# Attention block with residual, then quantised SiLU-gated feed-forward with residual

A Trainium2 kernel in raw Bass, and a series of changes to it. Each change is traced through the code, then its result is given.

The kernel projects context and layer-normalised `x` to keys, values and queries, runs softmax attention over 64 steps, adds the result to `y`, and applies a second layer norm and a gated feed-forward whose activations are quantised to 16 bits. Operands are split into fp16 upper and lower parts, and each product takes three matmuls per chunk, accumulated in a PSUM bank. One large `arena` in SBUF is reused by overlapping views from phase to phase. The tensor, scalar, vector and Pool engines and the DMA queue each run their own program, and counted semaphores alone order them. For every quantised activation tensor the vector engine collects extremes in `stats`, Pool (the tensor engine for the first tensor) spreads them over the partitions, and `quantiser` derives scale and bias.

## The inputs

The reference program's inputs, by name, type and shape:

~~~text
x: float32 [8, 128, 512]
ctx_4096: float32 [8, 128, 512]
L0_xattn_Wq: float32 [512, 4096]
L0_xattn_Wk: float32 [512, 512]
L0_xattn_Wv: float32 [512, 512]
L0_xattn_Wo: float32 [4096, 512]
L0_ffn_w_gate: float32 [1376, 512]
L0_ffn_w_up: float32 [1376, 512]
L0_ffn_w_down: float32 [512, 1376]
~~~

## The kernel

This version passes the check below. Parts that the changes do not touch are left out, as marked.

~~~python
from contextlib import ExitStack
import concourse.bass as bass
from concourse import mybir
F32 = mybir.dt.float32
F16 = mybir.dt.float16
I32 = mybir.dt.int32
ALU = mybir.AluOpType
ACT = mybir.ActivationFunctionType
AX = mybir.AxisListType
P = 128
B, T, H = 8, 128, 512
TOK = B * T
HC = H // P
NG, GH, D = 4, 8, 128
FF = 1376
FT = -(-FF // P)
BLK = 32
QUADS = 16
UNITS = 3 * FT
X_SCALE = 2.0 ** 6
W_SCALE = 2.0 ** 10
QKV_SCALE = 2.0 ** 6
P_SCALE = 2.0 ** 12
PROJ_OUT = QKV_SCALE / (X_SCALE * W_SCALE)
HEAD_OUT = QKV_SCALE / (P_SCALE * QKV_SCALE)
WO_OUT = 1.0 / (QKV_SCALE * W_SCALE)
SCORE = float(D) ** -0.5 / QKV_SCALE ** 2
QMAX = 65535.0
ROUND1 = 1.5 * 2.0 ** 23
SIG_STEPS = 65536.0
WMAX = 7.0
KB = 256
AHEAD = 2
Q_AHEAD = 6
STEPS = NG * QUADS
LATE = STEPS - Q_AHEAD
CAP = QMAX + 0.5 - 2.0 ** -6
SIG_TOP = 11.090339630053647
LOWEST = ((0, 4), (4, 8), (8, FT))
XQ_PIECES = [(0, 0, 256), (0, 256, 512)] + [(c, 0, 512) for c in range(1, HC)] + [(c, 512, 1024) for c in range(HC)]
OQ_PIECES = [(0, 0, 2), (0, 2, 5), (0, 5, FT)] + [(b, *span) for b in range(1, B) for span in ((0, 5), (5, FT))]
X2_AT = {60: (0, 1), 61: (2, 3), 62: (4, 5), 63: (6,)}
EXT_AT = {51: 0, 53: 1, 55: 2, 57: 3, 61: 4, 62: 5, 63: 6}
EARLY = 4
SLOT_OF = (5, 9, 13, 25)
WO_AT = (1, 2, 3, 4, 5, 6, 13, 14)
WQ_AT = (7, 8, 8, 9, 10, 10, 11, 11)
def units_at(t, stage):
    n = t - stage
    return (EARLY + n // 2,) if n >= 0 and n % 2 == 0 and EARLY + n // 2 < UNITS else ()
def units_in(slot, stage):
    return tuple(v for v, s in enumerate(SLOT_OF) if s + stage == slot)
def wo_at(t):
    g, k = t // QUADS, t % QUADS
    return tuple((g + 1) * GH + j for j in range(GH) if WO_AT[j] == k and g < NG - 1)
def wq_at(t):
    g, k = t // QUADS, t % QUADS
    return tuple((g + 1) * GH + j for j in range(GH) if WQ_AT[j] == k and g < NG - 1)
def build(nc, x, ctx_t, wq, wk, wv, wo, w_units, w_ready, out):
    stack = ExitStack()
    with stack:
        arena = stack.enter_context(nc.sbuf_tensor("arena", [P, 204 * KB], F32))
        def f32(kb, n):
            return arena[:, kb * KB:kb * KB + n]
        def f16(kb, n):
            return arena[:, kb * KB:kb * KB + n // 2].bitcast(F16)
        def small(name, shape, dt=F32):
            return stack.enter_context(nc.sbuf_tensor(name, shape, dt))
        def sem(name):
            return stack.enter_context(nc.semaphore(name))
# ... lines 71 to 77 left out
        p_16 = f16(0, 4096).rearrange("p (b r n) -> p b r n", b=2, r=2)
        pt_s = f16(8, 4096).rearrange("p (b r c t) -> p b r c t", b=2, r=2, c=2)
        o_s = f16(168, 1024).rearrange("p (r t) -> p r t", r=2)
        wq_raw = f32(170, 1024).rearrange("p (s c n) -> p s c n", s=2, c=HC)
        wo_raw = f32(174, 1024).rearrange("p (s n) -> p s n", s=2)
        f_raw = f32(178, 512)
        f_w = f32(180, 1024).rearrange("p (s n) -> p s n", s=2)
        f_out = f16(184, 2048).rearrange("p (s r n) -> p s r n", s=2, r=2)
        y = f32(188, 4096).rearrange("p (b h) -> p b h", b=B)
        ctx_raw = f32(144, 4096).rearrange("p (c t) -> p c t", c=HC)
        xln = f32(144, 4096).rearrange("p (b h) -> p b h", b=B)
        wkv_raw = f32(96, 4096).rearrange("p (m c n) -> p m c n", m=2, c=HC)
        wkv_s = f16(128, 8192).rearrange("p (m r c n) -> p m r c n", m=2, r=2, c=HC)
        wgu = f16(16, 2 * FT * 1024).rearrange("p (u r n) -> p u r n", u=2 * FT, r=2)
        xln2 = f32(112, 4096).rearrange("p (b h) -> p b h", b=B)
        x2t = f32(80, 4096).rearrange("p (c t) -> p c t", c=HC)
        xq = f16(0, 8192).rearrange("p (r c t) -> p r c t", r=2, c=HC)
        up = f32(60, FT * TOK).rearrange("p (t n) -> p t n", t=FT)
        gate = f32(104, FT * TOK).rearrange("p (t n) -> p t n", t=FT)
        oq = f16(104, 2 * FT * TOK).rearrange("p (r t n) -> p r t n", r=2, t=FT)
        wd_s = f16(148, FT * 1024).rearrange("p (u r n) -> p u r n", u=FT, r=2)
        ones = f32(178, P)
        sig = f32(170, 4096).rearrange("p (s n) -> p s n", s=4)
        x2t_i, up_i, gate_i, sig_i = (a.bitcast(I32) for a in (x2t, up, gate, sig))
        ident = small("ident", [P, P])
        warm = small("warm", [P, 512], F16)
        nraw = small("nraw", [P, 4])
        nmax = small("nmax", [P, 4])
        psums = small("psums", [P, 2, 4])
        rsum = small("rsum", [P, 2, 4])
        mhalf = small("mhalf", [P, B])
        bn = small("bn", [P, B, 6])
        mv = small("mv", [P, B, 2])
        veps = small("veps", [P, B])
        rstd = small("rstd", [P, B])
        amax = small("amax", [P, 2, 16])
        wscale = small("wscale", [P, 2, 16])
        winv = small("winv", [P, 2, 16])
        stats = small("stats", [P, 5, 2, 2 * FT + 1])
        x_worst = small("x_worst", [P, 4])
        top = small("top", [P, 4])
        spare = small("spare", [P, 1])
        top_i = top[:, :].bitcast(I32)
        y_ext = small("y_ext", [P, B, 2])
        worst = small("worst", [P, 2])
        worst_all = small("worst_all", [P, 2])
        qc = small("qc", [P, 5, 12])
        QX, QG, QU, QP, QO = range(5)
        psum = stack.enter_context(nc.psum_tensor("bank", [P, 8, 512], F32))
        banks = [psum[:, i, :] for i in range(8)]
        SC, OB, YB, QB, WB = 0, 4, 5, 6, 7
        def UP_BANK(n):
            return (4 + n) % 8
        ctx_loaded = [sem(f"ctx_loaded{c}") for c in range(HC + 1)]
        wk_loaded = [sem(f"wk_loaded{c}") for c in range(HC)]
# ... lines 133 to 177 left out
        def _(sp):
            for c in range(HC):
                sp.dma_start(wkv_raw[:, 0, c], wk_d[:, c]).then_inc(wk_loaded[c], 16)
                sp.dma_start(ctx_raw[:, c, 0:512], ctx_d[:, c, 0:512]).then_inc(ctx_loaded[c], 16)
            sp.dma_start(ctx_raw[:, :, 512:TOK], ctx_d[:, :, 512:TOK]).then_inc(ctx_loaded[HC], 16)
            sp.dma_start(wkv_raw[:, 1], wv_d).then_inc(wv_loaded, 16)
            sp.dma_start(y, x_d).then_inc(x_loaded, 16)
            def load_wq(n):
                if n >= 2:
                    sp.wait_ge(wq_lo, n - 1)
                sp.dma_start(wq_raw[:, n % 2], wq_d[:, :, n * D:(n + 1) * D]).then_inc(wq_loaded[n % 2], 16)
            def load_wo(n):
                if n >= 2:
                    sp.wait_ge(wo_lo, n - 1)
                sp.dma_start(wo_raw[:, n % 2], wo[n * D:(n + 1) * D, :]).then_inc(wo_loaded[n % 2], 16)
            def load_unit(v):
                if v >= 1:
                    sp.wait_ge(w_norm, v)
                sp.dma_start(f_raw, units_d[:, v, :]).then_inc(f_loaded, 16)
            def store_unit(v):
                sp.wait_ge(w_lo, v + 1)
                sp.dma_start(ready_d[:, v, :], f_out[:, v % 2].rearrange("p r n -> p (r n)")).then_inc(w_stored[v % 2], 16)
            def turn_p(t):
                sp.wait_ge(p_lo, t + 1)
                sp.dma_start_transpose(pt_s[:, t % 2].rearrange("p r c (h t) -> p (r c h) t", h=4),
                                       p_16[:, t % 2].rearrange("p r n -> p (r n)")).then_inc(pt_loaded[t % 2], 16)
            def load_turned(dst, u, loaded):
                sp.dma_start_transpose(dst.rearrange("p r (c n) -> p (r c) n", n=P), w_ready[u]).then_inc(loaded, 16)
# ... lines 206 to 259 left out
            def three(bank, a, b, chunks, start=True, stop=True):
                last = None
                for c in range(chunks):
                    for n, (i, j) in enumerate(((0, 0), (0, 1), (1, 0))):
                        last = nc.tensor.matmul(bank, a(i, c), b(j, c), start=start and c == 0 and n == 0,
                                                stop=stop and c == chunks - 1 and n == 2)
                return last
            def k_tile(slot, n, half, g):
                pe.wait_ge(kv_free, n)
                three(banks[g][:, :], lambda r, c: wkv_s[:, 0, r, c, g * D:(g + 1) * D],
                      lambda r, c: src_t[:, slot, r, c, half * 512:(half + 1) * 512], HC).then_inc(kv_mm, 1)
            def v_tile(slot, n, tile, j):
                pe.wait_ge(kv_free, n)
                three(banks[j][:, :], lambda r, c: src_t[:, slot, r, c, tile * P:(tile + 1) * P],
                      lambda r, c: wkv_s[:, 1, r, c, :], HC).then_inc(kv_mm, 1)
            def transpose_x(b):
                pe.wait_ge(ln_out, b + 1)
                pe.wait_ge(xt_free, b + 1)
                for c in range(HC):
                    mm = nc.tensor.transpose(banks[4 + b % 4][:, c * P:(c + 1) * P], xln[:, b, c * P:(c + 1) * P], ident[:, :])
                mm.then_inc(xt_mm, 1)
            def keep_warm(n):
                for _ in range(n):
                    nc.tensor.matmul(banks[OB][:, :], warm[:, 0:P], warm[:, :], start=True, stop=True)
# ... lines 284 to 310 left out
            def q_head(f, i):
                h, pair = 2 * (f % 4) + i, f % QUADS // 4
                return three(banks[QB + f % 2][:, i * 256:i * 256 + 256],
                             lambda r, c: wq_s[:, r, c, h * D:(h + 1) * D],
                             lambda r, c: src_t[:, 5, r, c, pair * 256:(pair + 1) * 256], HC)
            def q_first(f):
                if f % QUADS < 4:
                    pe.wait_ge(wq_lo, f // QUADS * GH + 2 * (f % QUADS) + 2)
                if f >= 2:
                    pe.wait_ge(q_lo, f - 1)
                q_head(f, 0)
            def q_second(f):
                q_head(f, 1).then_inc(q_mm, 1)
# ... lines 324 to 366 left out
            def transpose_x2(b):
                pe.wait_ge(ln2_out, b + 1)
                if b >= 2:
                    pe.wait_ge(x2_copied, b - 1)
                for c in range(HC):
                    mm = nc.tensor.transpose(banks[QB + b % 2][:, c * P:(c + 1) * P], xln2[:, b, c * P:(c + 1) * P], ident[:, :])
                mm.then_inc(x2_mm, 1)
            def x_value_tile(i):
                if i >= 2:
                    pe.wait_ge(kv_free, 27 + i)
                three(banks[OB + i % 2][:, :], lambda r, c: src_t[:, 5, r, c, i * P:(i + 1) * P],
                      lambda r, c: wkv_s[:, 1, r, c, :], HC).then_inc(kv_mm, 1)
# ... lines 379 to 416 left out
            def ffn_part(m, th, t, c, bank):
                for n, (i, j) in enumerate(((0, 0), (0, 1), (1, 0))):
                    mm = nc.tensor.matmul(banks[bank][:, :], wgu[:, m * FT + t, i, c * P:(c + 1) * P],
                                          xq[:, j, c, th * 512:(th + 1) * 512],
                                          start=c == 0 and n == 0, stop=c == HC - 1 and n == 2)
                return mm
            def gate_tiles(th, first):
                for t in range(first, FT):
                    pe.wait_ge(g_free, th * FT + t + 1)
                    for c in range(HC):
                        mm = ffn_part(0, th, t, c, t % 4)
                    mm.then_inc(g_mm, 1)
# ... lines 429 to 488 left out
        def _(act):
            def hi(dst, src, scale):
                return nc.scalar.activation(dst, src, ACT.Copy, scale=scale)
            def wq_upper(n):
                act.wait_ge(wq_loaded[n % 2], 16 * (n // 2 + 1))
                hi(wq_s[:, 0, :, n % GH * D:(n % GH + 1) * D], wq_raw[:, n % 2], W_SCALE).then_inc(wq_hi, 1)
            def wo_upper(n):
                act.wait_ge(wo_loaded[n % 2], 16 * (n // 2 + 1))
                hi(wo_s[:, n // GH % 2, 0, n % GH, :], wo_raw[:, n % 2], W_SCALE).then_inc(wo_hi, 1)
            def unit_hi(v):
                act.wait_ge(w_dq, v + 1)
                if v >= 2:
                    act.wait_ge(w_stored[v % 2], 16 * (v // 2))
                hi(f_out[:, v % 2, 0], f_w[:, v % 2], W_SCALE).then_inc(w_hi, 1)
            def k_hi(n, src, half, g, bank):
                act.wait_ge(kv_mm, n)
                at = half * 512 + src * TOK
                hi(kv[:, 1 + g, 0, at:at + 512], banks[bank][:, :], PROJ_OUT).then_inc(kv_hi, 1)
            def v_hi(n, col, bank):
                act.wait_ge(kv_mm, n)
                hi(kv[:, 1:5, 2, col:col + P], banks[bank][:, :].rearrange("p (g d) -> p g d", g=NG), PROJ_OUT).then_inc(kv_hi, 1)
            def xt_upper(b):
                act.wait_ge(xt_mm, b + 1)
                hi(src_t[:, 5, 0, :, b * P:(b + 1) * P], banks[4 + b % 4][:, :].rearrange("p (c t) -> p c t", c=HC),
                   X_SCALE).then_inc(xt_hi, 1)
            def q_upper(f):
                act.wait_ge(q_mm, f + 1)
                head = 2 * (f % 4)
                hi(q_s[:, f // 4 % 2, 0, head:head + 2, :], banks[QB + f % 2][:, :].rearrange("p (h t) -> p h t", h=2),
                   PROJ_OUT).then_inc(q_hi, 1)
            def exps(t):
                if t >= 2:
                    act.wait_ge(p_lo, t - 1)
                act.wait_ge(max_out, t + 1)
                for hh in range(4):
                    bank = banks[SC + 2 * (t % 2) + hh // 2]
                    nc.scalar.activation(p_s[:, t % 2, :, hh, :],
                                         bank[:, (hh % 2) * 256:(hh % 2) * 256 + 256].rearrange("p (c t) -> p c t", c=2), ACT.Exp,
                                         bias=nmax[:, hh:hh + 1], scale=SCORE,
                                         accum_out=psums[:, t % 2, hh:hh + 1]).then_inc(exp_out, 1)
            def p_upper(t):
                act.wait_ge(norm_out, t + 1)
                hi(p_16[:, t % 2, 0, :], p_s[:, t % 2].rearrange("p c h t -> p (c h t)"), 1.0).then_inc(p_hi, 1)
            def copy_x2(b):
                act.wait_ge(x2_mm, b + 1)
                nc.scalar.activation(x2t[:, :, b * P:(b + 1) * P], banks[QB + b % 2][:, :].rearrange("p (c t) -> p c t", c=HC),
                                     ACT.Copy, scale=1.0).then_inc(x2_copied, 1)
# ... lines 536 to 540 left out
            act.wait_ge(ctx_loaded[HC], 16)
            hi(src_t[:, 0, 0, :, 512:TOK], ctx_raw[:, :, 512:TOK], X_SCALE).then_inc(src_hi, 1)
            act.wait_ge(wv_loaded, 16)
            hi(wkv_s[:, 1, 0], wkv_raw[:, 1], W_SCALE).then_inc(wv_hi, 1)
# ... lines 545 to 572 left out
            for f in range(4, Q_AHEAD):
                q_upper(f)
            for t in range(STEPS):
                f = t + Q_AHEAD
                if t + 1 < STEPS:
                    p_upper(t + 1)
                for v in units_at(t, 2):
                    unit_hi(v)
                for n in wo_at(t):
                    wo_upper(n)
                if t + AHEAD < STEPS:
                    exps(t + AHEAD)
                act.wait_ge(pv_mm, t + 1)
                if t >= 1:
                    act.wait_ge(wo_mm, t)
                hi(o_s[:, 0, :], banks[OB][:, :], HEAD_OUT).then_inc(o_hi, 1)
                if f < STEPS:
                    q_upper(f)
                for b in X2_AT.get(t, ()):
                    copy_x2(b)
            copy_x2(B - 1)
            def rounded(dst, src, q):
                return nc.scalar.activation(dst, src, ACT.Identity, scale=qc[:, q, 6:7], bias=qc[:, q, 7:8])
            act.wait_ge(x2_copied, 8)
            act.wait_ge(q_inv, 1)
            for c, first, end in XQ_PIECES:
                rounded(x2t_i[:, c, first:end], x2t[:, c, first:end], QX).then_inc(xq_round, 1)
            act.wait_ge(ident_set, 2)
            nc.scalar.activation(spare[:, :], ident[:, 0:1], ACT.Sigmoid)
            def gate_round(t):
                rounded(gate_i[:, t, :], gate[:, t, :], QG).then_inc(g_round, 1)
            act.wait_ge(q_inv, 2)
            rounded(top_i[:, 0:1], worst_all[:, 0:1], QG).then_inc(top_round, 1)
            gate_round(0)
            gate_round(1)
            for t in range(FT):
# ... lines 609 to 615 left out
                act.wait_ge(g_arg, t + 1)
                nc.scalar.activation(sig[:, t % 4, :], sig[:, t % 4, :], ACT.Sigmoid).then_inc(sig_out, 1)
                act.wait_ge(sig_out, t + 1)
                nc.scalar.activation(sig_i[:, t % 4, :], sig[:, t % 4, :], ACT.Copy, scale=SIG_STEPS).then_inc(sig_round, 1)
            def p_rounded(t):
                rounded(gate_i[:, t, :], gate[:, t, :], QP).then_inc(p_round, 1)
            act.wait_ge(q_inv, 3)
            for t in range(FT):
                p_rounded(t)
            act.wait_ge(q_inv, 4)
            rounded(up_i[:, 0, 0:512], up[:, 0, 0:512], QU).then_inc(u_round, 1)
            rounded(up_i[:, 0, 512:TOK], up[:, 0, 512:TOK], QU).then_inc(u_round, 1)
            for t in range(1, FT):
                rounded(up_i[:, t, :], up[:, t, :], QU).then_inc(u_round, 1)
            def oq_half(i):
                b, first, end = OQ_PIECES[i]
                act.wait_ge(oq_round, i + 1)
                hi(oq[:, 0, first:end, b * P:(b + 1) * P], up_i[:, first:end, b * P:(b + 1) * P], 0.5).then_inc(oq_hi, 1)
            act.wait_ge(q_inv, 5)
            for i, (b, first, end) in enumerate(OQ_PIECES):
                rounded(up_i[:, first:end, b * P:(b + 1) * P], up[:, first:end, b * P:(b + 1) * P], QO).then_inc(oq_round, 1)
                if i < 3:
                    oq_half(i)
# ... lines 639 to 642 left out
        def _(dve):
            def lo(dst, src, part, scale):
                return nc.vector.scalar_tensor_tensor(out=dst, in0=src, scalar=scale, in1=part, op0=ALU.mult, op1=ALU.subtract)
            chained = [0]
            def chain(instruction):
                chained[0] += 1
                instruction.then_inc(dve_chain, 1)
                dve.wait_ge(dve_chain, chained[0])
# ... lines 651 to 653 left out
            nc.vector.memset(mhalf[:, :], -0.5).then_inc(mhalf_set, 1)
            nc.vector.memset(stats[:, :, :, :], 0.0).then_inc(stats_set, 1)
            dve.wait_ge(stats_set, 1)
            def k_lo(n, src, half, g, bank):
                dve.wait_ge(kv_hi, n)
                at = half * 512 + src * TOK
                lo(kv[:, 1 + g, 1, at:at + 512], banks[bank][:, :], kv[:, 1 + g, 0, at:at + 512], PROJ_OUT).then_inc(kv_free, 1)
            def v_lo(n, col, bank):
                dve.wait_ge(kv_hi, n)
                lo(kv[:, 1:5, 3, col:col + P], banks[bank][:, :].rearrange("p (g d) -> p g d", g=NG),
                   kv[:, 1:5, 2, col:col + P], PROJ_OUT).then_inc(kv_free, 1)
            def xt_lower(b):
                dve.wait_ge(xt_hi, b + 1)
                cols = slice(b * P, (b + 1) * P)
                lo(src_t[:, 5, 1, :, cols], banks[4 + b % 4][:, :].rearrange("p (c t) -> p c t", c=HC), src_t[:, 5, 0, :, cols],
                   X_SCALE).then_inc(xt_free, 1)
            def wq_lower(n):
                dve.wait_ge(wq_hi, n + 1)
                at = slice(n % GH * D, (n % GH + 1) * D)
                lo(wq_s[:, 1, :, at], wq_raw[:, n % 2], wq_s[:, 0, :, at], W_SCALE).then_inc(wq_lo, 1)
            def wo_lower(n):
                dve.wait_ge(wo_hi, n + 1)
                par, j = n // GH % 2, n % GH
                lo(wo_s[:, par, 1, j, :], wo_raw[:, n % 2], wo_s[:, par, 0, j, :], W_SCALE).then_inc(wo_lo, 1)
            def q_lower(f):
                dve.wait_ge(q_hi, f + 1)
                buf, head = f // 4 % 2, 2 * (f % 4)
                lo(q_s[:, buf, 1, head:head + 2, :], banks[QB + f % 2][:, :].rearrange("p (h t) -> p h t", h=2),
                   q_s[:, buf, 0, head:head + 2, :], PROJ_OUT).then_inc(q_lo, 1)
            def maxima(t):
                dve.wait_ge(sc_mm, t + 1)
                s = SC + 2 * (t % 2)
                nc.vector.tensor_reduce(nraw[:, :], psum[:, s:s + 2, :].rearrange("p b (h t) -> p (b h) t", h=2),
                                        AX.X, ALU.max, negate=True).then_inc(nraw_out, 1)
                dve.wait_ge(nraw_out, t + 1)
                nc.vector.tensor_scalar(nmax[:, :], nraw[:, :], SCORE, None, ALU.mult).then_inc(max_out, 1)
            def p_lower(t):
                dve.wait_ge(p_hi, t + 1)
                lo(p_16[:, t % 2, 1, :], p_s[:, t % 2].rearrange("p c h t -> p (c h t)"), p_16[:, t % 2, 0, :], 1.0).then_inc(p_lo, 1)
            def reciprocals(t):
                dve.wait_ge(exp_out, 4 * t + 4)
                nc.vector.reciprocal(rsum[:, t % 2, :], psums[:, t % 2, :]).then_inc(rsum_out, 1)
            def unit_scales(v):
                s = v % 2
                dve.wait_ge(f_loaded, (v + 1) * 16)
                if v >= 2:
                    dve.wait_ge(w_dq, v - 1)
                nc.vector.tensor_reduce(amax[:, s, :], f_raw.rearrange("p (n k) -> p n k", k=BLK), AX.X, ALU.max,
                                        apply_absolute_value=True).then_inc(amax_out, 1)
                dve.wait_ge(amax_out, v + 1)
                nc.vector.tensor_scalar(wscale[:, s, :], amax[:, s, :], 1.0 / WMAX, 1e-12, ALU.mult, ALU.max).then_inc(wscale_fl, 1)
                dve.wait_ge(wscale_fl, v + 1)
                nc.vector.reciprocal(winv[:, s, :], wscale[:, s, :]).then_inc(wscale_out, 1)
            def unit_round(v):
                w = f_w[:, v % 2, :]
                dve.wait_ge(w_norm, v + 1)
                nc.vector.tensor_scalar(w, w, ROUND1, ROUND1 - WMAX - 1, ALU.add, ALU.max).then_inc(w_clip, 1)
                dve.wait_ge(w_clip, v + 1)
                nc.vector.tensor_scalar(w, w, ROUND1 + WMAX, ROUND1, ALU.min, ALU.subtract).then_inc(w_round, 1)
            def unit_lo(v):
                dve.wait_ge(w_hi, v + 1)
                lo(f_out[:, v % 2, 1], f_w[:, v % 2], f_out[:, v % 2, 0], W_SCALE).then_inc(w_lo, 1)
            def y_extremes(b):
                nc.vector.tensor_reduce(y_ext[:, b, 0:1], y[:, b, :], AX.X, ALU.max)
                nc.vector.tensor_reduce(y_ext[:, b, 1:2], y[:, b, :], AX.X, ALU.min).then_inc(y_ext_out, 1)
            def ln2_stats(b):
                dve.wait_ge(y_add, (NG - 1) * B + b + 1)
                nc.vector.bn_stats(bn[:, b, :], y[:, b, :]).then_inc(ln2_stat, 1)
                dve.wait_ge(ln2_stat, b + 1)
                nc.vector.bn_aggr(mv[:, b, :], bn[:, b, :]).then_inc(ln2_mv, 1)
                dve.wait_ge(ln2_mv, b + 1)
                nc.vector.tensor_scalar(veps[:, b:b + 1], mv[:, b, 1:2], 1e-5, None, ALU.add).then_inc(ln2_var, 1)
            def ln2_apply(b):
                dve.wait_ge(ln2_rstd, b + 1)
                nc.vector.tensor_scalar(xln2[:, b, :], y[:, b, :], mv[:, b, 0:1], rstd[:, b:b + 1], ALU.subtract, ALU.mult).then_inc(ln2_out, 1)
            def ln2_extremes(b):
                y_extremes(b)
                dve.wait_ge(ln2_rstd, b + 1)
                dve.wait_ge(y_ext_out, b + 1)
                nc.vector.tensor_scalar(stats[:, QX, :, b], y_ext[:, b, :], mv[:, b, 0:1], rstd[:, b:b + 1],
                                        ALU.subtract, ALU.mult).then_inc(x2_stat, 1)
            def add_y(t):
                b = t % QUADS // 2
                dve.wait_ge(wo_mm, t + 1)
                nc.vector.scalar_tensor_tensor(out=y[:, b, :], in0=banks[YB][:, :], scalar=WO_OUT, in1=y[:, b, :],
                                               op0=ALU.mult, op1=ALU.add).then_inc(y_add, 1)
            for c in range(HC):
                dve.wait_ge(wk_hi, c + 1)
                lo(wkv_s[:, 0, 1, c], wkv_raw[:, 0, c], wkv_s[:, 0, 0, c], W_SCALE).then_inc(wk_lo, 1)
                dve.wait_ge(src_hi, c + 1)
                lo(src_t[:, 0, 1, c, 0:512], ctx_raw[:, c, 0:512], src_t[:, 0, 0, c, 0:512], X_SCALE).then_inc(src_lo, 1)
            dve.wait_ge(src_hi, HC + 1)
            lo(src_t[:, 0, 1, :, 512:TOK], ctx_raw[:, :, 512:TOK], src_t[:, 0, 0, :, 512:TOK], X_SCALE).then_inc(src_lo, 1)
            dve.wait_ge(wv_hi, 1)
            lo(wkv_s[:, 1, 1], wkv_raw[:, 1], wkv_s[:, 1, 0], W_SCALE).then_inc(wv_lo, 1)
            for slot in range(32):
                if slot == 8:
# ... lines 751 to 753 left out
                    dve.wait_ge(ln_mv, B)
                    nc.vector.tensor_scalar(veps[:, :], mv[:, :, 1], 1e-5, None, ALU.add).then_inc(ln_var, 1)
                    dve.wait_ge(ln_rstd, 1)
                    for b in range(B):
                        nc.vector.tensor_scalar(xln[:, b, :], y[:, b, :], mv[:, b, 0:1], rstd[:, b:b + 1],
                                                ALU.subtract, ALU.mult).then_inc(ln_out, 1)
                if slot == 24:
                    q_lower(0)
# ... lines 762 to 791 left out
                    unit_round(v)
                for v in units_in(slot, 3):
                    unit_lo(v)
            for f in range(4, Q_AHEAD):
                q_lower(f)
            for t in range(STEPS):
                f = t + Q_AHEAD
                final = t >= STEPS - QUADS
                if t + AHEAD < STEPS:
                    maxima(t + AHEAD)
                if t + 1 < STEPS:
                    p_lower(t + 1)
                if final and t % QUADS >= 3 and t % 2 == 1:
                    ln2_apply(t % QUADS // 2 - 1)
                for v in units_at(t, 0):
                    unit_scales(v)
                for v in units_at(t, 1):
                    unit_round(v)
                for v in units_at(t, 3):
                    unit_lo(v)
                for n in wo_at(t):
                    wo_lower(n)
                if t >= 2 and t % 2 == 0:
                    add_y(t - 1)
                if t + AHEAD < STEPS:
                    reciprocals(t + AHEAD)
                for n in wq_at(t):
                    wq_lower(n)
                if final and t % QUADS >= 2 and t % 2 == 0:
                    ln2_stats(t % QUADS // 2 - 1)
                dve.wait_ge(o_hi, t + 1)
                lo(o_s[:, 1, :], banks[OB][:, :], o_s[:, 0, :], HEAD_OUT).then_inc(o_lo, 1)
                if f < STEPS:
                    q_lower(f)
                if t in EXT_AT:
                    ln2_extremes(EXT_AT[t])
            nc.vector.memset(ones, 1.0).then_inc(ones_set, 1)
            add_y(STEPS - 1)
            ln2_stats(B - 1)
            ln2_extremes(B - 1)
            def worst_of(q, n):
                if q == QX:
                    nc.vector.tensor_reduce(worst[:, 0:1], stats[:, q, 0, 0:n + 1], AX.X, ALU.max)
                    red = nc.vector.tensor_reduce(worst[:, 1:2], stats[:, q, 1, 0:n + 1], AX.X, ALU.min, negate=True)
                elif q == QP:
                    nc.vector.tensor_scalar(worst[:, 0:1], stats[:, q, 0, 0:1], 0.0, None, ALU.max)
                    red = nc.vector.tensor_reduce(worst[:, 1:2], stats[:, q, 1, 0:n + 1], AX.X, ALU.max)
                else:
                    red = nc.vector.tensor_reduce(worst[:, :], stats[:, q, :, 0:n + 1], AX.X, ALU.max)
                red.then_inc(worst_out, 1)
            def quantiser(q, floor, sign=1.0):
                c, above, below = qc[:, q, :], worst_all[:, 0:1], worst_all[:, 1:2]
                chain(nc.vector.tensor_scalar(c[:, 2:3], above, below, floor, ALU.add, ALU.max))
                chain(nc.vector.reciprocal(c[:, 4:5], c[:, 2:3]))
                nc.vector.tensor_scalar(c[:, 6:7], c[:, 4:5], sign * QMAX, None, ALU.mult)
                chain(nc.vector.tensor_scalar(c[:, 8:9], c[:, 4:5], -QMAX, None, ALU.mult))
                nc.vector.tensor_scalar(c[:, 11:12], above, c[:, 8:9], None, ALU.mult)
                chain(nc.vector.tensor_scalar(c[:, 5:6], below, c[:, 8:9], ROUND1, ALU.mult, ALU.subtract))
                chain(nc.vector.tensor_scalar(c[:, 0:1], c[:, 5:6], ROUND1, c[:, 11:12], ALU.add, ALU.add))
                nc.vector.tensor_scalar(c[:, 7:8], c[:, 0:1], -CAP, CAP, ALU.min, ALU.add).then_inc(q_inv, 1)
            def scale_of(q, worth):
                chain(nc.vector.tensor_scalar(qc[:, q, 3:4], qc[:, q, 2:3], worth, 1.0 / QMAX, ALU.mult, ALU.mult))
            def floor_of(q, worth):
                chain(nc.vector.reciprocal(qc[:, q, 0:1], worth))
                chain(nc.vector.tensor_scalar(qc[:, q, 1:2], qc[:, q, 0:1], QMAX * 1e-12, None, ALU.mult))
            dve.wait_ge(x2_stat, B)
            worst_of(QX, B)
            ln2_apply(B - 1)
            dve.wait_ge(x_turned, 1)
            nc.vector.tensor_reduce(x_worst[0:1, 0:2], banks[SC][0:1, 0:2 * P].rearrange("p (n k) -> p n k", n=2),
                                    AX.X, ALU.max).then_inc(x_top, 1)
            dve.wait_ge(x_spread, 1)
            chain(nc.vector.tensor_copy(worst_all[:, :], banks[SC + 1][:, 0:2]))
            quantiser(QX, QMAX * 1e-12)
            scale_of(QX, 1.0)
            chain(nc.vector.tensor_scalar(qc[:, QX, 9:10], qc[:, QX, 3:4], 2.0 / W_SCALE, None, ALU.mult))
            for i, (c, first, end) in enumerate(XQ_PIECES):
                dve.wait_ge(xq_round, i + 1)
                nc.vector.tensor_scalar(xq[:, 0, c, first:end], x2t_i[:, c, first:end], 0.5, None, ALU.mult).then_inc(xq_hi, 1)
                dve.wait_ge(xq_hi, i + 1)
                lo(xq[:, 1, c, first:end], x2t_i[:, c, first:end], xq[:, 0, c, first:end], 0.5).then_inc(xq_lo, 1)
            floor_of(QG, qc[:, QX, 9:10])
            def evacuate_half(half):
                n = 2 * FT - 1
                part = banks[UP_BANK(n + half)][:, 0:256]
                dve.wait_ge(u_mm, n + half + 1)
                nc.vector.tensor_scalar(up[:, FT - 1, 512 + half * 256:768 + half * 256], part, 1.0, None,
                                        ALU.mult, ALU.max, accum_out=stats[:, QU, 0, n + half:n + half + 1])
                nc.vector.tensor_reduce(stats[:, QU, 1, n + half:n + half + 1], part, AX.X, ALU.min, negate=True).then_inc(u_free, 1)
            def evacuate(dst, q, n, bank, mm_sem, free_sem):
                th, t = n // FT, n % FT
                dve.wait_ge(mm_sem, n + 1)
                nc.vector.tensor_scalar(dst[:, t, th * 512:(th + 1) * 512], banks[bank][:, :], 1.0, None,
                                        ALU.mult, ALU.max, accum_out=stats[:, q, 0, n:n + 1])
                nc.vector.tensor_reduce(stats[:, q, 1, n:n + 1], banks[bank][:, :], AX.X, ALU.min, negate=True).then_inc(free_sem, 1)
            for n in range(2 * FT):
                evacuate(gate, QG, n, n % FT % 4, g_mm, g_free)
            dve.wait_ge(g_free, 2 * FT + 3)
            worst_of(QG, 2 * FT)
            dve.wait_ge(worst_red, 1)
            quantiser(QG, qc[:, QG, 1:2])
            scale_of(QG, qc[:, QX, 9:10])
            dve.wait_ge(top_round, 1)
            nc.vector.tensor_scalar(top[:, 1:2], top_i[:, 0:1], qc[:, QG, 3:4], SIG_TOP, ALU.mult, ALU.min).then_inc(top_arg, 1)
            def sigmoid_input(t):
                dve.wait_ge(g_round, t + 1)
                if t >= 4:
                    dve.wait_ge(gs_out, t - 3)
                nc.vector.tensor_scalar(sig[:, t % 4, :], gate_i[:, t, :], qc[:, QG, 3:4], SIG_TOP, ALU.mult, ALU.min).then_inc(g_arg, 1)
            def gate_product(t):
                dve.wait_ge(sig_round, t + 1)
                nc.vector.tensor_tensor_reduce(gate[:, t, :], sig_i[:, t % 4, :], gate_i[:, t, :], -1.0, 0.0,
                                               ALU.mult, ALU.max, stats[:, QP, 1, t:t + 1]).then_inc(gs_out, 1)
            sigmoid_input(0)
            chain(nc.vector.tensor_scalar(qc[:, QG, 10:11], qc[:, QG, 3:4], 1.0 / SIG_STEPS, None, ALU.mult))
            floor_of(QP, qc[:, QG, 10:11])
            for t in range(FT):
# ... lines 909 to 912 left out
                    gate_product(t - 1)
                if t == 2:
                    dve.wait_ge(top_step, 2)
                    nc.vector.tensor_tensor(stats[:, QP, 0, 0:1], top_i[:, 3:4], top_i[:, 0:1], ALU.mult).then_inc(top_out, 1)
            gate_product(FT - 1)
            dve.wait_ge(top_out, 1)
            dve.wait_ge(gs_out, FT)
            worst_of(QP, FT)
            evacuate(up, QU, FT, UP_BANK(FT), u_mm, u_free)
            dve.wait_ge(worst_red, 2)
            quantiser(QP, qc[:, QP, 1:2], -1.0)
            scale_of(QP, qc[:, QG, 10:11])
            for n in range(FT + 1, 2 * FT - 1):
                evacuate(up, QU, n, UP_BANK(n), u_mm, u_free)
            evacuate_half(0)
            evacuate_half(1)
            dve.wait_ge(u_free, 2 * FT + 1)
            worst_of(QU, 2 * FT)
            dve.wait_ge(worst_red, 3)
            quantiser(QU, qc[:, QG, 1:2])
            scale_of(QU, qc[:, QX, 9:10])
            chain(nc.vector.tensor_tensor(qc[:, QU, 10:11], qc[:, QU, 3:4], qc[:, QP, 3:4], ALU.mult))
            floor_of(QO, qc[:, QU, 10:11])
            def product(t, first, end, col, rounds):
                dve.wait_ge(u_round, rounds)
                return nc.vector.tensor_tensor_reduce(up[:, t, first:end], up_i[:, t, first:end], gate_i[:, t, first:end], 1.0, 0.0,
                                                      ALU.mult, ALU.max, stats[:, QO, 0, col:col + 1])
            dve.wait_ge(p_round, FT)
            product(0, 0, 512, FT, 1)
            product(0, 512, TOK, 0, 2).then_inc(o_prod, 1)
            for t in range(1, FT):
                product(t, 0, TOK, t, t + 2).then_inc(o_prod, 1)
            for k, (first, end) in enumerate(LOWEST):
                dve.wait_ge(o_prod, end)
                nc.vector.tensor_reduce(stats[:, QO, 1, k:k + 1], up[:, first:end, :], AX.XY, ALU.min, negate=True).then_inc(o_stat, 1)
            dve.wait_ge(o_stat, len(LOWEST))
            worst_of(QO, FT)
            dve.wait_ge(worst_red, 4)
            quantiser(QO, qc[:, QO, 1:2])
            scale_of(QO, qc[:, QU, 10:11])
            chain(nc.vector.tensor_scalar(qc[:, QO, 9:10], qc[:, QO, 3:4], 2.0 / W_SCALE, None, ALU.mult))
            for i in range(len(OQ_PIECES) + 4):
                if i < len(OQ_PIECES):
                    b, first, end = OQ_PIECES[i]
                    cols = slice(b * P, (b + 1) * P)
                    dve.wait_ge(oq_hi, i + 1)
                    lo(oq[:, 1, first:end, cols], up_i[:, first:end, cols], oq[:, 0, first:end, cols], 0.5).then_inc(oq_lo, 1)
                if i >= 6 and i % 2 == 0:
                    d = (i - 6) // 2
                    parts = ((0, 512),) if d < B - 1 else ((0, 256), (256, 512))
                    for n, (at, to) in enumerate(parts):
                        dve.wait_ge(d_mm, d + n + 1)
                        nc.vector.scalar_tensor_tensor(out=y[:, d, at:to], in0=banks[d % 4 + 4 * n][:, at:to], scalar=qc[:, QO, 9:10],
                                                       in1=y[:, d, at:to], op0=ALU.mult, op1=ALU.add).then_inc(y_ready, 1)
        @block.gpsimd
        def _(pool):
# ... lines 969 to 973 left out
            def normalise(t):
                pool.wait_ge(rsum_out, t + 1)
                for hh in range(4):
                    done = nc.gpsimd.tensor_scalar(p_s[:, t % 2, :, hh, :], p_s[:, t % 2, :, hh, :], rsum[:, t % 2, hh:hh + 1], P_SCALE,
                                                   ALU.mult, ALU.mult)
                done.then_inc(norm_out, 1)
            def wq_upper(n):
                j = n % GH
                pool.wait_ge(q_mm, (n // GH - 1) * QUADS + 13 + j // 2)
                pool.wait_ge(wq_loaded[j % 2], 16 * (n // 2 + 1))
                nc.gpsimd.tensor_scalar(wq_s[:, 0, :, j * D:(j + 1) * D], wq_raw[:, j % 2], W_SCALE, 1.0,
                                        ALU.mult, ALU.mult).then_inc(wq_hi, 1)
            def blocks(ap):
                return ap.rearrange("p (n k) -> p n k", k=BLK)
            def spread(scales):
                return scales.unsqueeze(2).to_broadcast([P, H // BLK, BLK])
            def unit_normalise(v):
                s = v % 2
                pool.wait_ge(wscale_out, v + 1)
                if v >= 2:
                    pool.wait_ge(w_lo, v - 1)
                nc.gpsimd.tensor_tensor(blocks(f_w[:, s, :]), blocks(f_raw), spread(winv[:, s, :]), ALU.mult).then_inc(w_norm, 1)
            def unit_dequantise(v):
                w = blocks(f_w[:, v % 2, :])
                pool.wait_ge(w_round, v + 1)
                nc.gpsimd.tensor_tensor(w, w, spread(wscale[:, v % 2, :]), ALU.mult).then_inc(w_dq, 1)
            def ln2_root(b):
                pool.wait_ge(ln2_var, b + 1)
                nc.gpsimd.tensor_tensor(rstd[:, b:b + 1], veps[:, b:b + 1], mhalf[:, b:b + 1], ALU.pow).then_inc(ln2_rstd, 1)
# ... lines 1003 to 1027 left out
            def all_reduce(n):
                pool.wait_ge(worst_out, n)
                nc.gpsimd.partition_all_reduce(worst_all[:, :], worst[:, :], P, bass.bass_isa.ReduceOp.max).then_inc(worst_red, 1)
            for n in (2, 3, 4, 5):
                all_reduce(n)
def kernel(**inputs):
# ... lines 1034 to 1038 left out
    def padded(w, axis):
        width = [(0, 0), (0, 0)]
        width[axis] = (0, FT * P - FF)
        return _np.pad(w, width)
# ... lines 1043 to 1055 left out
    for name, a in laid_out.items():
        arrays[f"in_{name}"] = _np.ascontiguousarray(a)
        args.append(nc.dram_tensor(f"in_{name}", a.shape, _mybir.dt.from_np(a.dtype), kind="ExternalInput").ap())
    args.append(nc.dram_tensor("w_ready", (UNITS, P, 2 * H), F16, kind="Internal").ap())
    args.append(nc.dram_tensor("out_0", (B, T, H), F32, kind="ExternalOutput").ap())
# ... lines 1061 to 1064 left out
~~~

## The check

Each version is built for the chip and then run in the instruction-level simulator with its race detector on. The run must end, and the outputs must be finite and agree with the reference within bounds. A version can fail by a data race (a PSUM bank conflict among them), a semaphore race, a deadlock, NaN or inf, wrong values, a read of memory that it has not written, or a refusal by the build. The simulator fills memory that was never written with NaN and refuses most reads of bytes that still belong to an earlier tile.

## Change 1, to the kernel above

~~~diff
--- before.py
+++ after.py
@@ -98,6 +98,7 @@
         wd_s = f16(148, FT * 1024).rearrange("p (u r n) -> p u r n", u=FT, r=2)
         ones = f32(178, P)
         sig = f32(170, 4096).rearrange("p (s n) -> p s n", s=4)
+        lows = f32(0, 3 * 2048).rearrange("p (k n) -> p k n", k=3)
         x2t_i, up_i, gate_i, sig_i = (a.bitcast(I32) for a in (x2t, up, gate, sig))
         ident = small("ident", [P, P])
         warm = small("warm", [P, 512], F16)
@@ -836,6 +837,9 @@
                 elif q == QP:
                     nc.vector.tensor_scalar(worst[:, 0:1], stats[:, q, 0, 0:1], 0.0, None, ALU.max)
                     red = nc.vector.tensor_reduce(worst[:, 1:2], stats[:, q, 1, 0:n + 1], AX.X, ALU.max)
+                elif q == QO:
+                    nc.vector.tensor_reduce(worst[:, 0:1], stats[:, q, 0, 0:n + 1], AX.X, ALU.max)
+                    red = nc.vector.tensor_reduce(worst[:, 1:2], lows[:, :, 2047:2048], AX.XY, ALU.min, negate=True)
                 else:
                     red = nc.vector.tensor_reduce(worst[:, :], stats[:, q, :, 0:n + 1], AX.X, ALU.max)
                 red.then_inc(worst_out, 1)
@@ -944,7 +948,10 @@
                 product(t, 0, TOK, t, t + 2).then_inc(o_prod, 1)
             for k, (first, end) in enumerate(LOWEST):
                 dve.wait_ge(o_prod, end)
-                nc.vector.tensor_reduce(stats[:, QO, 1, k:k + 1], up[:, first:end, :], AX.XY, ALU.min, negate=True).then_inc(o_stat, 1)
+                half = (end - first) * 512
+                tiles = up[:, first:end, :].rearrange("p t n -> p (t n)")
+                nc.vector.tensor_tensor_scan(lows[:, k, 2048 - half:2048], tiles[:, 0:half], tiles[:, half:2 * half], 0.0,
+                                             ALU.min, ALU.min).then_inc(o_stat, 1)
             dve.wait_ge(o_stat, len(LOWEST))
             worst_of(QO, FT)
             dve.wait_ge(worst_red, 4)
~~~

The minimum reductions over `up` in the `LOWEST` loop become `tensor_tensor_scan` instructions that write a new view `lows`, and `worst_of(QO, FT)` takes the lowest value from its last column. Two things are to be checked: whether every earlier access to the `xq` and `wgu` bytes under `lows` has finished before the scans write, and whether column 2047 of each `lows` row holds the minimum over both halves.

`lows = f32(0, 3 * 2048)` covers KB 0 to 24 of each partition: all of `xq` (KB 0 to 16) and units 0 to 3 of `wgu`, 2 KB each from KB 16. The vector engine itself wrote `xq`, and `floor_of(QG, ...)` behind those writes waits on `dve_chain`. The tensor engine's readers are the gate and up matmuls, those of `ffn_part` among them. Before the scans the vector engine has waited for `g_mm` up to 22 in `evacuate`, and in `evacuate_half(1)` for `u_mm` at 21 + 1 + 1 = 23. Matmuls complete in program order, as the Trainium skill says on its TensorE page, so every read of both views is over.

`half` is 2048, 2048 and 1536, so `tiles[:, 0:half]` and `tiles[:, half:2 * half]` together are the whole group. The scan carries a running minimum of both inputs from 0.0, and each output range `2048 - half:2048` ends at column 2047. The old reduction over 12 columns of zeroed `stats` also stopped at 0. `o_prod` at `end` covers the inputs and `o_stat` at 3 covers the read, so `worst[:, 1:2]` keeps its value.

Verdict: it passes the check.

Result: the version passed the check.

## Change 2, to the kernel above

~~~diff
--- before.py
+++ after.py
@@ -117,6 +117,7 @@
         x_worst = small("x_worst", [P, 4])
         top = small("top", [P, 4])
         spare = small("spare", [P, 1])
+        lowest = small("lowest", [P, 4])
         top_i = top[:, :].bitcast(I32)
         y_ext = small("y_ext", [P, B, 2])
         worst = small("worst", [P, 2])
@@ -944,8 +945,16 @@
                 product(t, 0, TOK, t, t + 2).then_inc(o_prod, 1)
             for k, (first, end) in enumerate(LOWEST):
                 dve.wait_ge(o_prod, end)
-                nc.vector.tensor_reduce(stats[:, QO, 1, k:k + 1], up[:, first:end, :], AX.XY, ALU.min, negate=True).then_inc(o_stat, 1)
+                if k >= 2:
+                    dve.wait_ge(o_stat, k - 1)
+                half = (end - first) * 512
+                tiles = up[:, first:end, :].rearrange("p t n -> p (t n)")
+                nc.vector.scalar_tensor_tensor(out=sig[:, :, :].rearrange("p s n -> p (s n)")[:, k % 2 * 2048:k % 2 * 2048 + half],
+                                               in0=tiles[:, 0:half], scalar=1.0, in1=tiles[:, half:2 * half],
+                                               op0=ALU.mult, op1=ALU.min, accum_out=lowest[:, k:k + 1]).then_inc(o_stat, 1)
             dve.wait_ge(o_stat, len(LOWEST))
+            nc.vector.tensor_scalar(stats[:, QO, 1, 0:3], lowest[:, 0:3], -1.0, None, ALU.mult).then_inc(o_stat, 1)
+            dve.wait_ge(o_stat, len(LOWEST) + 1)
             worst_of(QO, FT)
             dve.wait_ge(worst_red, 4)
             quantiser(QO, qc[:, QO, 1:2])
~~~

The `LOWEST` reductions become `scalar_tensor_tensor` instructions writing alternate halves of `sig`, with `accum_out` in `lowest`, a wait on `o_stat` before the third, and a final negation into `stats`. Two things are to be checked: whether each pass takes in all products of its group after they are written, and whether the wait for `o_stat` at `k - 1` orders the two writes of the same half of `sig`.

`half` is 2048, 2048 and 1536, so `tiles[:, 0:half]` and `tiles[:, half:2 * half]` together hold all products of a group of 4, 4 or 3 tiles, and `o_prod` at `end` says that they are written. op0 multiplies by 1.0 and changes nothing. op1 `ALU.min` takes the smaller of each pair. `lowest[:, k:k + 1]` is one column per pass. `o_stat` at 3 precedes the negation into `stats[:, QO, 1, 0:3]`, and `o_stat` at 4 precedes `worst_of`. Column 3 of `lowest` is neither written nor read.

Passes 0 and 1 write columns 0:2048 and 2048:4096 of `sig`, which are disjoint. Pass 2 writes 0:1536 again, and for k = 2 the wait is `o_stat` at 1, the increment of pass 0. The two writes are ordered. Earlier uses of `sig` are over as well: each `gate_product` waited for `sig_round`, and `gs_out` was awaited at `FT` = 11 before `worst_of(QP, FT)`. `worst[:, 1:2]` receives the lowest of the three values in `lowest[:, 0:3]`, negated, or 0 if that is larger.

Verdict: it passes the check.

Result: the version passed the check.

## Change 3, to the kernel above

~~~diff
--- before.py
+++ after.py
@@ -801,8 +801,6 @@
                     maxima(t + AHEAD)
                 if t + 1 < STEPS:
                     p_lower(t + 1)
-                if final and t % QUADS >= 3 and t % 2 == 1:
-                    ln2_apply(t % QUADS // 2 - 1)
                 for v in units_at(t, 0):
                     unit_scales(v)
                 for v in units_at(t, 1):
@@ -823,8 +821,8 @@
                 lo(o_s[:, 1, :], banks[OB][:, :], o_s[:, 0, :], HEAD_OUT).then_inc(o_lo, 1)
                 if f < STEPS:
                     q_lower(f)
-                if t in EXT_AT:
-                    ln2_extremes(EXT_AT[t])
+                if final and t % QUADS >= 2 and t % 2 == 0:
+                    ln2_apply(t % QUADS // 2 - 1)
             nc.vector.memset(ones, 1.0).then_inc(ones_set, 1)
             add_y(STEPS - 1)
             ln2_stats(B - 1)
~~~

In the vector engine's main loop, `ln2_apply` moves to the end of the even steps of the final group, and the `ln2_extremes` calls scheduled by `EXT_AT` are removed. Two things are to be checked: whether `x2_stat` still reaches the `B` awaited before `worst_of(QX, B)`, and whether `ln2_root` can raise `ln2_rstd` for each `ln2_apply` without needing a later vector instruction.

`EXT_AT` scheduled `ln2_extremes` for 0 to 6, and the call after the loop does `B - 1` = 7: eight calls, each raising `y_ext_out` and `x2_stat` once. Call b waits for `y_ext_out` at `b + 1`, which guards its own reductions, so the counts belong to these calls alone. With seven removed, `x2_stat` can reach only 1 of the 8 awaited. An earlier wait is met first: `ln2_extremes(B - 1)` raises `y_ext_out` to 1 and then waits for it at 8. The vector engine stops there.

`ln2_apply(b)` now ends step 2b + 2 of the final group, for b = 0 to 6. `ln2_stats(b)` is issued earlier in that same step and raises `ln2_var` to `b + 1`, the one wait in `ln2_root(b)`. That function needs no later vector instruction.

The stop spreads. `worst_of(QX, B)` is not issued, so `worst_out` stays 0. `ln2_apply(B - 1)` follows it, so `ln2_out` stays 7, short of the 8 that `transpose_x2(7)` needs. `x2_mm` stays 7, `copy_x2(B - 1)` waits for 8, and `y_ready` is never raised: a deadlock.

Verdict: it deadlocks.

Result: the version deadlocked.

~~~text
DeadlockException: Deadlock detected!
simulate(): machine quiescent with 26 timeline(s) still parked — deadlock:
  core 0 I-486: parked on SemWait { wait: SyncWait { sync_type: semaphore, id: 215, ant_name: Some("y_ready"), wait_mode: sem_ge_imm, wait_value: Some(1), wait_reg: None }, receive_overhead_ns: 0 }
  core 0 I-4962: parked on DeviceAcquire { device: Engine { engine: PE, component: WAIT_STAGE }, role: OTHER, parts: DeviceParts { mask: 65535, mode: 0 } }
  core 0 I-4962: parked on SemWait { wait: SyncWait { sync_type: semaphore, id: 188, ant_name: Some("worst_out"), wait_mode: sem_ge_imm, wait_value: Some(1), wait_reg: None }, receive_overhead_ns: 29 }
  core 0 I-4963: parked on DeviceAcquire { device: Engine { engine: PE, component: WAIT_STAGE }, role: OTHER, parts: DeviceParts { mask: 65535, mode: 0 } }
[cut]
~~~
